# A change to a kernel

A Trainium2 kernel in raw Bass. Each change is traced through the code before it is run; then its result is given, and at the end why.

## The inputs

From the reference program:

~~~python
kernel_name = 'mk_dlrm_tower_d1_rec_r8_0800b3'
~~~

The reference program's inputs, by name, type and shape:

~~~text
r_dense_t: float32 [512, 256]
ids: int32 [512, 26]
tbl_0: float32 [1250, 64]
tbl_1: float32 [12500, 64]
tbl_2: float32 [12500, 64]
tbl_3: float32 [1250, 64]
tbl_4: float32 [1000, 64]
tbl_5: float32 [1000, 64]
tbl_6: float32 [12500, 64]
tbl_7: float32 [1250, 64]
tbl_8: float32 [1250, 64]
tbl_9: float32 [1250, 64]
tbl_10: float32 [1000, 64]
tbl_11: float32 [12500, 64]
tbl_12: float32 [1000, 64]
tbl_13: float32 [1000, 64]
tbl_14: float32 [1000, 64]
tbl_15: float32 [125000, 64]
tbl_16: float32 [1250, 64]
tbl_17: float32 [125000, 64]
tbl_18: float32 [1250, 64]
tbl_19: float32 [125000, 64]
tbl_20: float32 [12500, 64]
tbl_21: float32 [12500, 64]
tbl_22: float32 [1000, 64]
tbl_23: float32 [1000, 64]
tbl_24: float32 [12500, 64]
tbl_25: float32 [1000, 64]
W_top1: float32 [768, 512]
b_top1: float32 [512]
W_top2: float32 [512, 256]
b_top2: float32 [256]
W_top3: float32 [256, 1]
L0_rec_Wd: float32 [128, 256]
L0_rec_gd: float32 [128]
L0_rec_bd: float32 [128]
L0_rec_Ws: float32 [128, 64]
L0_rec_gs: float32 [128]
L0_rec_bs: float32 [128]
L0_rec_Wsi: float32 [32, 26]
L0_rec_gsi: float32 [32]
L0_rec_bsi: float32 [32]
L0_rec_Wl: float32 [512, 528]
L0_rec_gl: float32 [512]
L0_rec_bl: float32 [512]
~~~

## The kernel

This version passes the check below. Parts that the changes do not touch are left out, as marked.

~~~python
import numpy as np
import concourse.bass as bass
from concourse import mybir
from contextlib import ExitStack
BATCH = 512
N_SP = 26
D_SP = 64
E = 128
PROJ = 32
D_DENSE = 256
MAXD = 512
DIMS = 384
H1, H2 = 512, 256
EPS = 1e-5
P = 128
WAKE = 10
TILES = BATCH // P
HALF = P // 2
GROUPS = HALF * N_SP // P
CHUNKS = 4
EX = HALF // CHUNKS
SLOTS = 2 * EX // 4
COLS = EX * PROJ
# ... lines 24 to 28 left out
PAIR_CHUNKS = PROJ // 2 * PROJ // P
EXTRA = 2 + 2 * PROJ
GRAM = 2 + PROJ
DUP = PROJ // 2
ZB = 2 + (GRAM + DUP) * PROJ
def feature_pairs():
    k = 1 + np.arange(PAIR_CHUNKS)[:, None, None] * 4 + np.arange(4)[None, :, None]
    first = np.broadcast_to(np.arange(PROJ)[None, None, :], (PAIR_CHUNKS, 4, PROJ))
    return first.reshape(PAIR_CHUNKS, P), ((first + k) % PROJ).reshape(PAIR_CHUNKS, P), \
        np.broadcast_to(k, first.shape).reshape(PAIR_CHUNKS, P)
def example_order():
    order = np.zeros(P, np.int64)
    for b in range(P):
        half, m, i = b // HALF, b % HALF // EX, b % EX
# ... lines 43 to 49 stand in the diff
    with ctx:
        def sb(name, shape, dt=F32):
            return ctx.enter_context(nc.sbuf_tensor(name, shape, dt))
        def bank(name, cols=512):
# ... lines 54 to 59 left out
        A = sb("setup_a_sb", [P, setup_a.shape[1]])
        B = sb("setup_b_sb", [P, setup_b.shape[1]])
        a_at, b_at = [0], [0]
        def part(of, at, n):
            at[0] += n
            return of[:, at[0] - n:at[0]]
        ident = part(A, a_at, P)
        centre = part(A, a_at, P)
        same_half = part(A, a_at, P)
        ws2 = part(A, a_at, P)
        gs_row = part(A, a_at, E)
# ... lines 71 to 78 stand in the diff
        gl = part(B, b_at, 3)
        bl = part(B, b_at, 3)
        b1 = part(B, b_at, HT)
        b2 = part(B, b_at, H2 // P)
        w3 = part(B, b_at, H2 // P)
        gb = part(B, b_at, 4 * PAIR_CHUNKS).rearrange("p (w c) -> p w c", w=4)
        gb_x = part(B, b_at, 2)[0:PROJ, :]
        hot = part(B, b_at, 3 * PAIR_CHUNKS * EXTRA).rearrange("p (w c n) -> p w c n", w=3, c=PAIR_CHUNKS)
        hot_x = part(B, b_at, 2 * EXTRA)[0:PROJ, :].rearrange("p (w n) -> p w n", w=2)
# ... lines 88 to 104 stand in the diff
        m_sel = sb("m_sel", [P, PAIR_CHUNKS, EXTRA])
        m_tmp = sb("m_tmp", [P, PAIR_CHUNKS, EXTRA])
        m_x = sb("m_x", [PROJ, EXTRA])
        w1 = sb("w1", [P, 3, H1])
        w1_d = sb("w1_d", [P, 2, H1])
        w2 = sb("w2", [P, HT, H2])
        bias1 = sb("bias1", [P, HT])
# ... lines 112 to 114 left out
        xt = sb("xt", [P, BATCH])
        x_sq = sb("x_sq", [P, BATCH])
        x_std = sb("x_std", [P, BATCH])
        h1_dense = sb("h1_dense", [P, HT, BATCH])
        rows_t = sb("rows_t", [P, 4, P])
        prod = sb("prod", [P, 4, 2, D_SP])
# ... lines 121 to 127 stand in the diff
        y_inv = sb("y_inv", [P, 2 * EX])
        tok = sb("tok", [P, 2, 2 * EX, GRAM])
        grams = sb("grams", [P, GRAM, CHUNKS * SLOTS])
        zb = sb("zb", [P, ZB])
        zp = sb("zp", [P, PAIR_CHUNKS * P])
        zt = sb("zt", [P, PAIR_CHUNKS + 1, P])
        zc = sb("zc", [P, 4, P])
        z_sq = sb("z_sq", [P, 4, P])
        z_sum = sb("z_sum", [P, P])
        z_std = sb("z_std", [P, P])
        z_inv = sb("z_inv", [P, P])
        h1_pre = sb("h1_pre", [P, HT, P])
        h1 = sb("h1", [P, HT, P])
        h2 = sb("h2", [P, H2 // P, P])
        y_sb = sb("y_sb", [1, BATCH])
        p_rt = bank("p_rt")
        p_q = bank("p_q")
        p_mix = bank("p_mix")
        p_y = bank("p_y", 1024)
        p_g = bank("p_g")
        p_a = bank("p_a")
        p_b = bank("p_b")
        def sems(*names):
            return [ctx.enter_context(nc.semaphore(name)) for name in names]
        ids_in, a_in, b_in, wp_in, w1_in, w1_d_in, w2_in, dn_in = sems(
            "ids_in", "a_in", "b_in", "wp_in", "w1_in", "w1_d_in", "w2_in", "dn_in")
        ones_made, tok_ones_made, dve_step, idx_made = sems("ones_made", "tok_ones_made", "dve_step", "idx_made")
        ws_centred, col_sums, ws_ws, x_proj, x_var, x_squared, x_rooted, extra_done, bias_done = sems(
            "ws_centred", "col_sums", "ws_ws", "x_proj", "x_var", "x_squared", "x_rooted", "extra_done",
            "bias_done")
        wsi_ready, wsc_ready, quad_ready, wd_ready, proj_ready, shift_ready, select_ready, x_ready = sems(
            "wsi_ready", "wsc_ready", "quad_ready", "wd_ready", "proj_ready", "shift_ready", "select_ready", "x_ready")
        dense_done, dense_out, pair_means, extra_mean, pairs_ready, wf_ready, bias_ready, top_ready = sems(
            "dense_done", "dense_out", "pair_means", "extra_mean", "pairs_ready", "wf_ready", "bias_ready", "top_ready")
        bias_out, bias_turned, share_ready = sems("bias_out", "bias_turned", "share_ready")
        gathered = sems(*[f"gathered{m}" for m in range(CHUNKS)])
        rt_done, rt_out, q_done, prod_done, q_red, q_rooted, q_inverted, rows_scaled, mix_done, mix_out = sems(
            "rt_done", "rt_out", "q_done", "prod_done", "q_red", "q_rooted", "q_inverted", "rows_scaled",
            "mix_done", "mix_out")
        y_done, y_squared, y_red, y_rooted, y_inverted, tok_made, x_put, gram_done, gram_out = sems(
            "y_done", "y_squared", "y_red", "y_rooted", "y_inverted", "tok_made", "x_put", "gram_done", "gram_out")
        z_turned, zb_made, zt_done, zt_out, zc_done, zc_out, z_squared, z_summed, zvar_done, z_rooted = sems(
            "z_turned", "zb_made", "zt_done", "zt_out", "zc_done", "zc_out", "z_squared", "z_summed", "zvar_done",
            "z_rooted")
        z_inverted, h1_done, h1_scaled, h1_summed, h1_out, h2_done, h2_out, out_done, out_put, stored = sems(
# ... lines 173 to 175 left out
        def back(t, m, k):
            return (t, m - k) if k <= m else (t - 1, m - k + CHUNKS)
        def real(t, m=0):
            return not isinstance(t, int) or 0 <= t < TILES
        def n(t, m=0):
            return CHUNKS * t + m + 1
# ... lines 182 to 187 stand in the diff
            return (lo - EX * m) * PROJ, (hi - EX * m) * PROJ, lo - FIRST_EX[g], hi - FIRST_EX[g]
        @block.sync
        def _(sp):
            sp.dma_start(ids_sb[:, :, :], ids).then_inc(ids_in, 16)
            sp.dma_start(A[:, :], setup_a).then_inc(a_in, 16)
# ... lines 193 to 196 left out
            sp.dma_start(wp[:, :, :], w_pairs).then_inc(wp_in, 16)
            sp.dma_start(wx[:, :], w_dense_token).then_inc(wp_in, 16)
            sp.wait_ge(gathered[0], 32 * len(PAIRS[0]))
            for k in range(3):
                sp.dma_start(w1[:, k, :], w_top1[:, k, :]).then_inc(w1_in, 16)
            for k in range(HT // 2):
                sp.dma_start(w2[:, 2 * k:2 * k + 2, :], w_top2[:, 2 * k:2 * k + 2, :]).then_inc(w2_in, 16)
            sp.wait_ge(out_put, TILES)
            sp.dma_start(out, y_sb[:, :]).then_inc(stored, 16)
            sp.wait_ge(stored, 16)
        @block.gpsimd
        def _(pool):
# ... lines 209 to 213 left out
            for t in range(TILES):
                for m in range(CHUNKS):
                    if t:
                        pool.wait_ge(mix_done, n(t - 1, min(m + 1, CHUNKS - 1)))
# ... lines 218 to 225 left out
        def _(pe):
            pe.wait_ge(ones_made, 1)
            for _ in range(WAKE):
                pe.matmul(p_b[:, 0:P], ones[:, :], ones[:, :], start=True, stop=True)
            pe.wait_ge(a_in, 16)
# ... lines 231 to 237 stand in the diff
            pe.wait_ge(dn_in, 32)
            for k in range(2):
                mm = pe.matmul(p_a[:, :], wd[:, k, :], dn[:, k, :], start=(k == 0), stop=(k == 1))
            mm.then_inc(x_proj, 1)
            pe.wait_ge(x_squared, 1)
            pe.matmul(p_b[:, :], ones[:, :], x_sq[:, :], start=True, stop=True).then_inc(x_var, 1)
            def dense_share(h):
                at = {0: p_y[:, 0:BATCH], 1: p_y[:, BATCH:2 * BATCH], 2: p_g[:, :], 3: p_b[:, :]}[h]
# ... lines 246 to 248 left out
                for k in range(2):
                    mm = pe.matmul(at, w1_d[:, k, h * P:(h + 1) * P], dn[:, k, :], start=(k == 0), stop=(k == 1))
                mm.then_inc(dense_done, 1)
            def extra_weights(chunks):
                pe.wait_ge(select_ready, 1)
# ... lines 254 to 257 left out
                if PAIR_CHUNKS - 1 in chunks:
                    pe.matmul(p_b[0:EXTRA, :], m_x[:, :], wx[:, :], start=False, stop=True).then_inc(extra_done, 1)
            def top_bias():
                pe.wait_ge(dense_out, HT)
                pe.wait_ge(b_in, 16)
                pe.wait_ge(w1_in, 48)
                for k in range(3):
                    mm = pe.matmul(p_b[0:1, :], bl[:, k:k + 1], w1[:, k, :], start=(k == 0), stop=(k == 2))
                mm.then_inc(bias_done, 1)
            def turn_bias():
                pe.wait_ge(bias_out, 1)
                for h in range(HT):
                    mm = pe.matmul(p_b[:, h * P:(h + 1) * P], bias_row[:, h * P:(h + 1) * P], ones[0:1, :],
                                   start=True, stop=True)
                mm.then_inc(bias_turned, 1)
            def transpose_rows(t, m):
                pe.wait_ge(gathered[m], 32 * len(PAIRS[m]) * (t + 1))
                for i, g in enumerate(PAIRS[m]):
                    mm = pe.transpose(p_rt[:, i * P:(i + 1) * P],
                                      rows[:, g, :, :].rearrange("p h d -> p (h d)"), ident)
                mm.then_inc(rt_done, 1)
            def quad_rows(t, m):
                pe.wait_ge(rt_out, n(t, m))
                for i in range(len(PAIRS[m])):
                    mm = pe.matmul(p_q[:, i * P:(i + 1) * P], rows_t[:, i, :], quad[:, :], start=True, stop=True)
                mm.then_inc(q_done, 1)
            def mix_tables(t, m):
                pe.wait_ge(rows_scaled, n(t, m))
                for i, g in enumerate(NEEDS[m]):
                    lo, hi, j0, j1 = chunk_cols(g, m)
                    mm = pe.matmul(p_mix[:, lo:hi], rows[:, g, :, :].rearrange("p h d -> p (h d)"),
                                   proj[:, g, j0:j1, :], start=(i == 0), stop=(i == len(NEEDS[m]) - 1),
# ... lines 290 to 302 stand in the diff
                free_after(pe, gram_out, n(t, m) - 1)
                for b in range(2 * EX):
                    j, s = b % 4, (EX // 4) * (b // EX) + b % EX // 4
                    mm = pe.matmul(p_g[32 * j:32 * j + 32, s * GRAM:(s + 1) * GRAM], tok[:, m % 2, b, 2:GRAM],
# ... lines 307 to 349 stand in the diff
                if real(t):
                    transpose_rows(t, m)
                if m == 0 and isinstance(t, int) and t == 0:
                    dense_share(2)
                if m == 1 and real(t - 2):
                    feature_variance(t - 2)
                if real(*before):
                    mix_tables(*before)
                if m == 0 and real(t - 2):
                    interact(t - 2)
                if m == 2 and real(t - 2):
                    top2(t - 2)
                if real(t):
                    quad_rows(t, m)
                if m == 3 and real(t - 1):
                    turn_features(t - 1)
                if real(*third):
                    token_products(*third)
                if m == 1 and real(t - 2):
                    top1(t - 2)
                if m == 2 and real(t - 2):
                    top3(t - 2)
                if real(*before):
                    widen(*before)
            dense_share(0)
            pe.wait_ge(quad_ready, 1)
            pe.wait_ge(proj_ready, 1)
            dense_share(1)
            step(0, 0)
            dense_share(3)
            pe.wait_ge(dense_out, 2)
            pe.wait_ge(shift_ready, 1)
            step(0, 1)
            top_bias()
            pe.wait_ge(proj_ready, 2)
            step(0, 2)
            turn_bias()
            extra_weights([0, 1])
            step(0, 3)
            extra_weights([2, 3])
            step(1, 0)
            step(1, 1)
            step(1, 2)
            pe.wait_ge(x_ready, TILES)
            pe.wait_ge(wf_ready, 1)
            step(1, 3)
            pe.wait_ge(pairs_ready, PAIR_CHUNKS)
            pe.wait_ge(top_ready, 3)
            pe.wait_ge(w2_in, 32)
# ... lines 399 to 407 stand in the diff
            act.activation(q_std[:, 0, 0:1], eps, ACT.Sqrt)
            act.wait_ge(x_proj, 1)
            act.activation(x_sq[:, :], p_a[:, :], ACT.Square, scale=float(E) ** -0.5).then_inc(x_squared, 1)
            act.wait_ge(x_var, 1)
            act.activation(x_std[:, :], p_b[:, :], ACT.Sqrt, bias=eps).then_inc(x_rooted, 1)
            def rows_out(t, m):
                act.wait_ge(rt_done, n(t, m))
                w = len(PAIRS[m]) * P
# ... lines 416 to 422 stand in the diff
                act.activation(q_std[:, 0:k, :], q_var[:, 0:k, :], ACT.Sqrt, bias=eps).then_inc(q_rooted, 1)
            def gram_move(t, m):
                if m == 0:
                    free_after(act, zb_made, t)
                act.wait_ge(gram_done, n(t, m))
                act.activation(grams[:, :, m * SLOTS:(m + 1) * SLOTS].rearrange("p c s -> p s c"),
                               p_g[:, 0:SLOTS * GRAM].rearrange("p (s c) -> p s c", c=GRAM),
                               ACT.Copy).then_inc(gram_out, 1)
            def put_dense_token(t, m):
                if isinstance(t, int):
                    act.wait_ge(x_ready, t + 1)
                src = xt[:, bass.ds(t * P, P)].rearrange("p (j s) -> p s j", j=4)[:, m * SLOTS:(m + 1) * SLOTS, :]
                act.activation(tok[:, m % 2, :, 0].rearrange("p (s j) -> p s j", j=4), src, ACT.Copy)\
                    .then_inc(x_put, 1)
            def square(t, m):
                for half in range(2):
                    act.wait_ge(y_done, 2 * n(t, m) - 1 + half)
                    act.activation(sq[:, half * COLS:(half + 1) * COLS], p_y[:, half * COLS:(half + 1) * COLS],
                                   ACT.Square, scale=float(PROJ) ** -0.5).then_inc(y_squared, 1)
            def token_root(t, m):
                act.wait_ge(y_red, 2 * n(t, m))
                act.activation(y_std[:, :], y_var[:, :], ACT.Sqrt, bias=eps).then_inc(y_rooted, 1)
            def dense_move(h):
                act.wait_ge(dense_done, h + 1)
                at = {0: p_y[:, 0:BATCH], 1: p_y[:, BATCH:2 * BATCH], 2: p_g[:, :], 3: p_b[:, :]}[h]
                act.activation(h1_dense[:, h, :], at, ACT.Copy).then_inc(dense_out, 1)
            def centre_extra():
                act.wait_ge(extra_mean, 1)
                act.activation(wf[:, :], p_b[0:EXTRA, :], ACT.Identity, bias=less_mean_x).then_inc(wf_ready, 1)
            def scale_pairs(c):
                act.wait_ge(pair_means, 1)
                act.wait_ge(extra_done, 1)
                act.activation(wp[:, c, :], wp[:, c, :], ACT.Identity, bias=less_mean[:, c:c + 1],
                               scale=aa[:, c:c + 1]).then_inc(pairs_ready, 1)
# ... lines 457 to 493 stand in the diff
                    rows_out(t, m)
                if m == 0 and isinstance(t, int) and t == 0:
                    dense_move(2)
                if m == 1 and real(t - 2):
                    feature_root(t - 2)
                if real(*second):
                    token_root(*second)
                if real(*before):
                    mix_move(*before)
                if m == 0 and real(t - 2):
                    interactions_out(t - 2)
                if m == 2 and real(t - 2):
                    relu2(t - 2)
                if m == 3 and real(t - 1):
                    features_out(t - 1)
                if real(t):
                    row_root(t, m)
                if real(*third):
                    gram_move(*third)
                if m == 2 and real(t - 2):
                    outputs(t - 2)
                if between:
                    between()
                if real(*before):
                    put_dense_token(*before)
                    square(*before)
                if m == 1 and real(t - 2):
                    relu1(t - 2)
            dense_move(0)
            dense_move(1)
            step(0, 0)
# ... lines 525 to 542 stand in the diff
            def done(i):
                steps[0] += 1
                i.then_inc(dve_step, 1)
                dve.wait_ge(dve_step, steps[0])
            dve.memset(ones[:, :], 1.0).then_inc(ones_made, 1)
            dve.memset(tok[:, :, :, 1], 1.0)
            dve.memset(zb[:, 0:1], 0.0)
            done(dve.memset(zb[:, 1:2], 1.0))
            dve.wait_ge(a_in, 16)
            mean_t, mean_r = small[0:N_SP, 0:1], small[:, 8:8 + GROUPS]
            done(dve.tensor_reduce(mean_t, wsi_t, AX.X, ALU.add))
            done(dve.tensor_scalar(mean_t, mean_t, 1.0 / PROJ, None, ALU.mult))
# ... lines 555 to 561 stand in the diff
            done(dve.tensor_scalar(mean_d, mean_d, 1.0 / E, None, ALU.mult))
            dve.tensor_tensor(wd[:, :, :], wd[:, :, :], mean_d.unsqueeze(2).broadcast_to([P, 2, E]),
                              ALU.subtract).then_inc(wd_ready, 1)
            done(dve.tensor_reduce(mean_r, wsi_rows, AX.X, ALU.add))
            done(dve.tensor_scalar(mean_r, mean_r, 1.0 / PROJ, None, ALU.mult))
            done(dve.tensor_tensor(wsi_rows, wsi_rows, mean_r.unsqueeze(2).broadcast_to([P, GROUPS, PROJ]),
                                   ALU.subtract))
            def make_proj(g0, g1):
                wide = [P, g1 - g0, SPAN, PROJ]
# ... lines 571 to 595 stand in the diff
                done(dve.reciprocal(xt[:, at], x_std[:, at]))
                done(dve.tensor_tensor(xt[:, at], xt[:, at], p_a[:, at], ALU.mult))
                dve.tensor_scalar(xt[:, at], xt[:, at], gd, bd, ALU.mult, ALU.add).then_inc(x_ready, 1)
            def selectors():
                dve.wait_ge(b_in, 16)
                dve.tensor_tensor(ac, gb[:, 0, :], gb[:, 3, :], ALU.mult)
# ... lines 602 to 610 left out
                dve.scalar_tensor_tensor(out=m_x[:, :], in0=hot_x[:, 1, :], scalar=gb_x[:, 1:2], in1=m_x[:, :],
                                         op0=ALU.mult, op1=ALU.add).then_inc(select_ready, 1)
            def pair_sums(chunks):
# ... lines 614 to 616 left out
                if PAIR_CHUNKS - 1 in chunks:
                    done(i)
                    dve.scalar_tensor_tensor(out=less_mean, in0=row_sum, scalar=-1.0 / MAXD, in1=aa, op0=ALU.mult,
                                             op1=ALU.mult).then_inc(pair_means, 1)
            def extra_sums():
                dve.wait_ge(extra_done, 1)
                done(dve.tensor_reduce(row_sum_x, p_b[0:EXTRA, :], AX.X, ALU.add))
                dve.tensor_scalar(less_mean_x, row_sum_x, -1.0 / MAXD, None, ALU.mult).then_inc(extra_mean, 1)
# ... lines 625 to 628 left out
            def scale_rows(t, m):
                k, g0 = len(PAIRS[m]), PAIRS[m][0]
                here = rows[:, g0:g0 + k, :, :]
                dve.wait_ge(q_done, n(t, m))
                dve.tensor_tensor(prod[:, 0:k, :, :], p_q[:, 0:k * P].rearrange("p (g h d) -> p g h d", h=2, d=D_SP),
                                  here, ALU.mult).then_inc(prod_done, 1)
                dve.wait_ge(prod_done, n(t, m))
                dve.tensor_reduce(q_var[:, 0:k, :], prod[:, 0:k, :, :], AX.X, ALU.add).then_inc(q_red, 1)
# ... lines 637 to 639 left out
                dve.tensor_tensor(here, here, q_inv[:, 0:k, :].unsqueeze(3).broadcast_to([P, k, 2, D_SP]),
                                  ALU.mult).then_inc(rows_scaled, 1)
            def token_variance(t, m):
                for half in range(2):
                    dve.wait_ge(y_squared, 2 * n(t, m) - 1 + half)
                    dve.tensor_reduce(y_var[:, half * EX:(half + 1) * EX],
                                      sq[:, half * COLS:(half + 1) * COLS].rearrange("p (b q) -> p b q", q=PROJ),
                                      AX.X, ALU.add).then_inc(y_red, 1)
            def make_tokens(t, m):
                dve.wait_ge(y_rooted, n(t, m))
                dve.reciprocal(y_inv[:, :], y_std[:, :]).then_inc(y_inverted, 1)
                dve.wait_ge(y_inverted, n(t, m))
                free_after(dve, gram_done, n(t, m) - 2)
                for half in range(2):
                    b = slice(half * EX, (half + 1) * EX)
                    dve.tensor_tensor(tok[:, m % 2, b, 2:GRAM],
                                      p_y[:, half * COLS:(half + 1) * COLS].rearrange("p (b q) -> p b q", q=PROJ),
                                      y_inv[:, b].unsqueeze(2).broadcast_to([P, EX, PROJ]), ALU.mult)\
                        .then_inc(tok_made, 1)
            def features(t):
                dve.wait_ge(gram_out, n(t, CHUNKS - 1))
                free_after(dve, zt_done, t)
                dve.transpose(zb[:, 2:2 + GRAM * PROJ], grams[:, :, :].rearrange("p c s -> p (c s)"))\
                    .then_inc(z_turned, 1)
                dve.wait_ge(z_turned, 2 * t + 1)
                at = 2 + GRAM * PROJ
                dve.tensor_copy(zb[:, at:at + DUP * PROJ], zb[:, 2 + 2 * PROJ:2 + (2 + DUP) * PROJ])\
                    .then_inc(z_turned, 1)
                dve.wait_ge(z_turned, 2 * t + 2)
                base = zb[:, EXTRA + PROJ:EXTRA + PROJ + 1]
                diagonals = bass.AP(base.tensor, base.offset, [base.ap[0], [PROJ, PROJ // 2], [PROJ + 1, PROJ]])
                dve.tensor_copy(zp[:, :].rearrange("p (k q) -> p k q", q=PROJ), diagonals).then_inc(zb_made, 1)
            def sum_squares(t):
                dve.wait_ge(z_squared, t + 1)
                dve.tensor_reduce(z_sum[:, :], z_sq[:, :, :].rearrange("p o b -> p b o"), AX.X, ALU.add)\
                    .then_inc(z_summed, 1)
            def invert_deviation(t):
# ... lines 677 to 686 stand in the diff
                    .then_inc(h1_summed, 1)
            def step(t, m, between=None):
                before, second = (back(t, m, k) for k in (1, 2))
                if real(*second):
                    make_tokens(*second)
                if m == 1 and real(t - 2):
                    invert_deviation(t - 2)
                if real(t):
                    scale_rows(t, m)
                if m == 0 and real(t - 2):
                    sum_squares(t - 2)
                if m == 1 and real(t - 2):
                    first_layer(t - 2)
                if m == 2 and real(t - 1):
                    features(t - 1)
                if between:
                    between()
                if real(*before):
                    token_variance(*before)
            dve.wait_ge(b_in, 16)
            selectors()
            step(0, 0)
            dense_token(0)
            step(0, 1, lambda: make_proj(LAST_OF[0] + 1, GROUPS))
            pair_sums([0, 1])
            step(0, 2, lambda: finish_bias())
# ... lines 713 to 728 stand in the diff
    x = {k: np.asarray(v) for k, v in inputs.items()}
    tables = [x[f"tbl_{k}"] for k in range(N_SP)]
    table = np.concatenate(tables, axis=0)
    starts = np.cumsum([0] + [t.shape[0] for t in tables[:-1]]).astype(np.int32)
# ... lines 733 to 737 left out
        return np.ascontiguousarray(np.concatenate(out, axis=1))
# ... lines 739 to 741 left out
    of_table, of_example = flat % N_SP, flat // N_SP
    offsets = np.tile(starts[of_table].T, (1, 2))
    ids = x["ids"].reshape(TILES, 2 * GROUPS, P).transpose(2, 0, 1)
    ids = np.ascontiguousarray(np.concatenate([ids, offsets[:, None, :]], axis=1)).astype(np.int32)
    wsi, ws = x["L0_rec_Wsi"], x["L0_rec_Ws"]
# ... lines 747 to 758 stand in the diff
    twice = (k == PROJ // 2) & (first >= PROJ // 2)
    wl_t = x["L0_rec_Wl"].T
    w_pairs = wl_t[i * (i - 1) // 2 + j]
    w_pairs[twice] = 0
    w_pairs = np.ascontiguousarray(w_pairs.transpose(1, 0, 2))
# ... lines 764 to 778 left out
    w1 = x["W_top1"]
    w1, w1_dense = (w.reshape(-1, P, H1).transpose(1, 0, 2) for w in (w1[:DIMS], w1[MAXD:]))
    w2 = x["W_top2"].reshape(H1 // P, P, H2).transpose(1, 0, 2)
# ... lines 782 to 797 left out
~~~

## The check

Each version is built for the chip and then run in the instruction-level simulator with its race detector on. The run must end, and the outputs must be finite and agree with the reference within bounds. A version can fail by a data race, a semaphore race, a deadlock, NaN or inf, wrong values, a read of memory that it has not written, or a refusal by the build. The simulator fills memory that was never written with NaN and refuses most reads of bytes that still belong to an earlier tile. The race detector takes semaphore waits and drains, with what follows from them, as order. Queue order serves between TensorE's matmuls and transposes, except in the row-tile case below; on another engine it does not order a compute instruction's write after an earlier compute instruction's read, whatever the distance. It also counts as data races, when nothing orders them, two engines on one PSUM bank and 32-partition quadrant, reads included; two matmuls from different row tiles of one tiling mode into one bank and quadrant; and two Pool instructions in which different Q7 cores both read or both write the same 16 partitions, the cores being counted from each operand's start partition. A wait on an engine's compute instruction covers its earlier compute instructions. Most reads of SBUF or PSUM bytes last written under another tensor's name are refused, padding included.

## Change 1, to the kernel above

~~~diff
--- before.py
+++ after.py
@@ -43,7 +43,7 @@
         order[32 * (i % 4) + SLOTS * m + (EX // 4) * half + i // 4] = b
     return order
 def dlrm_tower(nc, table, ids, setup_a, setup_b, w_pairs, w_dense_token, w_top1, w_top1_dense, w_top2, dense, w_dense, out):
-    F32, BF16, I32 = mybir.dt.float32, mybir.dt.bfloat16, mybir.dt.int32
+    F32, I32 = mybir.dt.float32, mybir.dt.int32
     ALU, ACT, AX = mybir.AluOpType, mybir.ActivationFunctionType, mybir.AxisListType
     HT = H1 // P
     ctx = ExitStack()
@@ -71,8 +71,7 @@
         wsi_rows = part(A, a_at, GROUPS * PROJ).rearrange("p (g q) -> p g q", g=GROUPS)
         own = part(A, a_at, GROUPS * SPAN).rearrange("p (g j) -> p g j", g=GROUPS)
         wsi_t = part(A, a_at, PROJ)[0:N_SP, :]
-        bs_row = part(A, a_at, E)[0:9, :]
-        pick = part(A, a_at, 6)[0:9, :]
+        bs_row = part(A, a_at, E)[D_SP:D_SP + 1, :]
         eps = part(A, a_at, 1)
         gd = part(B, b_at, 1)
         bd = part(B, b_at, 1)
@@ -88,17 +87,13 @@
         ones = sb("ones", [P, P])
         quad = sb("quad", [P, P])
         wsc = sb("wsc", [P, P])
-        ws_g = sb("ws_g", [P, E])
+        ws_g = sb("ws_g", [D_SP + 1, E])
         proj = sb("proj", [P, GROUPS, SPAN, PROJ])
-        shift_l = sb("shift_l", [9, E], BF16)
-        shift_r = sb("shift_r", [9, EX, PROJ], BF16)
         wsi_c = sb("wsi_c", [N_SP, PROJ])
         small = sb("small", [P, 64])
         ac, ca, cc, aa = (small[:, 32 + 4 * k:36 + 4 * k] for k in range(4))
         row_sum, less_mean = small[:, 48:52], small[:, 52:56]
         row_sum_x, less_mean_x = small[0:EXTRA, 56:57], small[0:EXTRA, 57:58]
-        split = sb("split", [9, 2, E + PROJ])
-        split_h = sb("split_h", [9, 3, E + PROJ], BF16)
         wp = sb("wp", [P, PAIR_CHUNKS, MAXD])
         wx = sb("wx", [PROJ, MAXD])
         wf = sb("wf", [EXTRA, MAXD])
@@ -121,7 +116,7 @@
         q_var = sb("q_var", [P, 4, 2])
         q_std = sb("q_std", [P, 4, 2])
         q_inv = sb("q_inv", [P, 4, 2])
-        mix = sb("mix", [P, COLS])
+        mix = sb("mix", [D_SP + 1, 2, EX, PROJ])
         sq = sb("sq", [P, 2 * COLS])
         y_var = sb("y_var", [P, 2 * EX])
         y_std = sb("y_std", [P, 2 * EX])
@@ -182,6 +177,9 @@
         def free_after(eng, sem, count):
             if not isinstance(count, int) or count > 0:
                 eng.wait_ge(sem, count)
+        def banks(t):
+            last = isinstance(t, int) and t == TILES - 1
+            return (p_mix, p_rt) if last else (p_a, p_b)
         def chunk_cols(g, m):
             lo = max(FIRST_EX[g], EX * m)
             hi = min((P * g + P - 1) // N_SP, EX * m + EX - 1) + 1
@@ -231,7 +229,8 @@
             pe.matmul(p_rt[:, 0:P], centre, ws2, start=True, stop=True)
             pe.matmul(p_rt[:, P:2 * P], ws2, centre, start=True, stop=True).then_inc(ws_centred, 1)
             pe.wait_ge(wsi_ready, 1)
-            pe.matmul(p_q[0:9, 0:PROJ], ones[0:N_SP, 0:9], wsi_c[:, :], start=True, stop=True).then_inc(col_sums, 1)
+            pe.matmul(p_q[D_SP:D_SP + 1, 0:PROJ], ones[0:N_SP, 0:1], wsi_c[:, :], start=True, stop=True)\
+                .then_inc(col_sums, 1)
             pe.wait_ge(wsc_ready, 1)
             pe.matmul(p_mix[:, 0:P], wsc[:, :], wsc[:, :], start=True, stop=True).then_inc(ws_ws, 1)
             pe.wait_ge(wd_ready, 1)
@@ -290,13 +289,12 @@
                                    skip_group_check=True)
                 mm.then_inc(mix_done, 1)
             def widen(t, m):
-                pe.wait_ge(mix_out, n(t, m))
                 for half in range(2):
+                    pe.wait_ge(mix_out, 2 * n(t, m) - 1 + half)
                     free_after(pe, tok_made, 2 * n(t, m) - 3 + half)
-                    o = p_y[:, half * COLS:(half + 1) * COLS]
-                    r = slice(half * D_SP, (half + 1) * D_SP)
-                    pe.matmul(o, ws_g[r, :], mix[r, :], start=True, stop=False)
-                    pe.matmul(o, shift_l[:, :], shift_r[:, :, :], start=False, stop=True).then_inc(y_done, 1)
+                    pe.matmul(p_y[:, half * COLS:(half + 1) * COLS], ws_g[:, :],
+                              mix[:, half, :, :].rearrange("p b q -> p (b q)"), start=True, stop=True)\
+                        .then_inc(y_done, 1)
             def token_products(t, m):
                 pe.wait_ge(tok_made, 2 * n(t, m))
                 pe.wait_ge(x_put, n(t, m))
@@ -307,43 +305,49 @@
                                    tok[:, m % 2, b, :], start=True, stop=True)
                 mm.then_inc(gram_done, 1)
             def turn_features(t):
+                to, to_b = banks(t)
                 pe.wait_ge(zb_made, t + 1)
                 free_after(pe, out_put, t)
-                pe.transpose(p_b[0:EXTRA, 0:P], zb[:, 0:EXTRA], ident)
-                pe.matmul(p_b[0:1, 0:P], ones[:, 0:1], xt[:, bass.ds(t * P, P)], start=True, stop=True)
+                pe.transpose(to_b[0:EXTRA, 0:P], zb[:, 0:EXTRA], ident)
+                pe.matmul(to_b[0:1, 0:P], ones[:, 0:1], xt[:, bass.ds(t * P, P)], start=True, stop=True)
                 for c in range(PAIR_CHUNKS):
-                    mm = pe.transpose(p_a[:, c * P:(c + 1) * P], zp[:, c * P:(c + 1) * P], ident)
+                    mm = pe.transpose(to[:, c * P:(c + 1) * P], zp[:, c * P:(c + 1) * P], ident)
                 mm.then_inc(zt_done, 1)
             def interact(t):
+                to, _ = banks(t)
                 pe.wait_ge(zt_out, t + 1)
                 for o in range(4):
                     for c in range(PAIR_CHUNKS):
-                        pe.matmul(p_a[:, o * P:(o + 1) * P], wp[:, c, o * P:(o + 1) * P], zt[:, c, :],
+                        pe.matmul(to[:, o * P:(o + 1) * P], wp[:, c, o * P:(o + 1) * P], zt[:, c, :],
                                   start=(c == 0), stop=False)
-                    mm = pe.matmul(p_a[:, o * P:(o + 1) * P], wf[:, o * P:(o + 1) * P],
+                    mm = pe.matmul(to[:, o * P:(o + 1) * P], wf[:, o * P:(o + 1) * P],
                                    zt[0:EXTRA, PAIR_CHUNKS, :], start=False, stop=True)
                 mm.then_inc(zc_done, 1)
             def feature_variance(t):
+                _, to_b = banks(t)
                 pe.wait_ge(z_summed, t + 1)
-                pe.matmul(p_b[:, 0:P], ones[:, :], z_sum[:, :], start=True, stop=True).then_inc(zvar_done, 1)
+                pe.matmul(to_b[:, 0:P], ones[:, :], z_sum[:, :], start=True, stop=True).then_inc(zvar_done, 1)
             def top1(t):
+                to, _ = banks(t)
                 pe.wait_ge(zc_out, t + 1)
                 for h in range(HT):
                     for k in range(3):
-                        mm = pe.matmul(p_a[:, h * P:(h + 1) * P], w1[:, k, h * P:(h + 1) * P], zc[:, k, :],
+                        mm = pe.matmul(to[:, h * P:(h + 1) * P], w1[:, k, h * P:(h + 1) * P], zc[:, k, :],
                                        start=(k == 0), stop=(k == 2))
                 mm.then_inc(h1_done, 1)
             def top2(t):
+                _, to_b = banks(t)
                 pe.wait_ge(h1_out, t + 1)
                 for o in range(H2 // P):
                     for k in range(HT):
-                        mm = pe.matmul(p_b[:, o * P:(o + 1) * P], w2[:, k, o * P:(o + 1) * P], h1[:, k, :],
+                        mm = pe.matmul(to_b[:, o * P:(o + 1) * P], w2[:, k, o * P:(o + 1) * P], h1[:, k, :],
                                        start=(k == 0), stop=(k == HT - 1))
                 mm.then_inc(h2_done, 1)
             def top3(t):
+                to, _ = banks(t)
                 pe.wait_ge(h2_out, t + 1)
                 for k in range(H2 // P):
-                    mm = pe.matmul(p_a[0:1, 0:P], w3[:, k:k + 1], h2[:, k, :], start=(k == 0), stop=(k == 1))
+                    mm = pe.matmul(to[0:1, 0:P], w3[:, k:k + 1], h2[:, k, :], start=(k == 0), stop=(k == 1))
                 mm.then_inc(out_done, 1)
             def step(t, m):
                 before, third = back(t, m, 1), back(t, m, 3)
@@ -399,9 +403,23 @@
             with pe.Fori(2, TILES) as t:
                 for m in range(CHUNKS):
                     step(t, m)
-            for t in range(TILES, TILES + 2):
-                for m in range(3 if t > TILES else CHUNKS):
-                    step(t, m)
+            t, u = TILES - 1, TILES - 2
+            mix_tables(t, 3)
+            token_products(t, 1)
+            widen(t, 3)
+            token_products(t, 2)
+            interact(u)
+            token_products(t, 3)
+            feature_variance(u)
+            top1(u)
+            turn_features(t)
+            interact(t)
+            top2(u)
+            feature_variance(t)
+            top1(t)
+            top3(u)
+            top2(t)
+            top3(t)
         @block.scalar
         def _(act):
             act.wait_ge(a_in, 16)
@@ -416,7 +434,9 @@
                 act.activation(rows_t[:, 0:len(PAIRS[m]), :], p_rt[:, 0:w], ACT.Copy).then_inc(rt_out, 1)
             def mix_move(t, m):
                 act.wait_ge(mix_done, n(t, m))
-                act.activation(mix[:, :], p_mix[:, :], ACT.Copy).then_inc(mix_out, 1)
+                for half in range(2):
+                    act.activation(mix[0:D_SP, half, :, :].rearrange("p b q -> p (b q)"),
+                                   p_mix[half * D_SP:(half + 1) * D_SP, :], ACT.Copy).then_inc(mix_out, 1)
             def row_root(t, m):
                 act.wait_ge(q_red, n(t, m))
                 k = len(PAIRS[m])
@@ -457,37 +477,41 @@
             def bias_move():
                 act.wait_ge(bias_done, 1)
                 act.activation(bias_row[:, :], p_b[0:1, :], ACT.Copy).then_inc(bias_out, 1)
-            def add_bias(blocks):
+            def add_bias(h):
                 act.wait_ge(bias_ready, 1)
-                for h in blocks:
-                    act.activation(h1_dense[:, h, :], h1_dense[:, h, :], ACT.Identity, bias=bias1[:, h:h + 1])\
-                        .then_inc(share_ready, 1)
+                act.activation(h1_dense[:, h, :], h1_dense[:, h, :], ACT.Identity, bias=bias1[:, h:h + 1])\
+                    .then_inc(share_ready, 1)
             def scale_top(k):
                 act.wait_ge(bias_done, 1)
                 act.activation(w1[:, k, :], w1[:, k, :], ACT.Copy, scale=gl[:, k:k + 1]).then_inc(top_ready, 1)
             def features_out(t):
+                to, to_b = banks(t)
                 act.wait_ge(zt_done, t + 1)
-                act.activation(zt[:, 0:PAIR_CHUNKS, :], p_a[:, :], ACT.Copy)
-                act.activation(zt[0:EXTRA, PAIR_CHUNKS, :], p_b[0:EXTRA, 0:P], ACT.Copy).then_inc(zt_out, 1)
+                act.activation(zt[:, 0:PAIR_CHUNKS, :], to[:, :], ACT.Copy)
+                act.activation(zt[0:EXTRA, PAIR_CHUNKS, :], to_b[0:EXTRA, 0:P], ACT.Copy).then_inc(zt_out, 1)
             def interactions_out(t):
+                to, _ = banks(t)
                 act.wait_ge(zc_done, t + 1)
-                act.activation(zc[:, :, :], p_a[:, :], ACT.Copy).then_inc(zc_out, 1)
+                act.activation(zc[:, :, :], to[:, :], ACT.Copy).then_inc(zc_out, 1)
                 act.wait_ge(zc_out, t + 1)
                 act.activation(z_sq[:, :, :], zc[:, :, :], ACT.Square, scale=float(MAXD) ** -0.5).then_inc(z_squared, 1)
             def feature_root(t):
+                _, to_b = banks(t)
                 act.wait_ge(zvar_done, t + 1)
-                act.activation(z_std[:, :], p_b[:, 0:P], ACT.Sqrt, bias=eps).then_inc(z_rooted, 1)
+                act.activation(z_std[:, :], to_b[:, 0:P], ACT.Sqrt, bias=eps).then_inc(z_rooted, 1)
             def relu1(t):
                 act.wait_ge(h1_summed, t + 1)
                 act.activation(h1[:, :, :], h1_pre[:, :, :], ACT.Relu).then_inc(h1_out, 1)
             def relu2(t):
+                _, to_b = banks(t)
                 act.wait_ge(h2_done, t + 1)
                 for o in range(H2 // P):
-                    i = act.activation(h2[:, o, :], p_b[:, o * P:(o + 1) * P], ACT.Relu, bias=b2[:, o:o + 1])
+                    i = act.activation(h2[:, o, :], to_b[:, o * P:(o + 1) * P], ACT.Relu, bias=b2[:, o:o + 1])
                 i.then_inc(h2_out, 1)
             def outputs(t):
+                to, _ = banks(t)
                 act.wait_ge(out_done, t + 1)
-                act.activation(y_sb[:, bass.ds(t * P, P)], p_a[0:1, 0:P], ACT.Copy).then_inc(out_put, 1)
+                act.activation(y_sb[:, bass.ds(t * P, P)], to[0:1, 0:P], ACT.Copy).then_inc(out_put, 1)
             def step(t, m, between=None):
                 before, second, third = (back(t, m, k) for k in (1, 2, 3))
                 if real(t):
@@ -525,18 +549,34 @@
             step(0, 1, lambda: dense_move(3))
             bias_move()
             step(0, 2, lambda: scale_top(0))
-            step(0, 3, lambda: [scale_top(k) for k in (1, 2)])
-            step(1, 0, lambda: [scale_pairs(c) for c in (0, 1)])
-            step(1, 1, lambda: [scale_pairs(c) for c in (2, 3)])
-            centre_extra()
-            step(1, 2, lambda: add_bias([0, 1]))
-            step(1, 3, lambda: add_bias([2, 3]))
+            step(0, 3, lambda: [scale_top(1), scale_top(2), add_bias(0)])
+            step(1, 0, lambda: [scale_pairs(0), scale_pairs(1)])
+            step(1, 1, lambda: [scale_pairs(2), add_bias(1)])
+            step(1, 2, lambda: [scale_pairs(3), centre_extra()])
+            step(1, 3, lambda: [add_bias(2), add_bias(3)])
             with act.Fori(2, TILES) as t:
                 for m in range(CHUNKS):
                     step(t, m)
-            for t in range(TILES, TILES + 2):
-                for m in range(3 if t > TILES else CHUNKS):
-                    step(t, m)
+            t, u = TILES - 1, TILES - 2
+            token_root(t, 2)
+            mix_move(t, 3)
+            gram_move(t, 1)
+            put_dense_token(t, 3)
+            square(t, 3)
+            gram_move(t, 2)
+            token_root(t, 3)
+            interactions_out(u)
+            gram_move(t, 3)
+            feature_root(u)
+            features_out(t)
+            relu1(u)
+            interactions_out(t)
+            relu2(u)
+            feature_root(t)
+            outputs(u)
+            relu1(t)
+            relu2(t)
+            outputs(t)
         @block.vector
         def _(dve):
             steps = [0]
@@ -555,7 +595,7 @@
             dve.tensor_scalar(wsi_c[:, :], wsi_t, mean_t, None, ALU.subtract).then_inc(wsi_ready, 1)
             dve.wait_ge(ws_centred, 1)
             dve.tensor_copy(wsc[:, :], p_rt[:, 0:P]).then_inc(wsc_ready, 1)
-            dve.tensor_tensor(ws_g[:, :], p_rt[:, P:2 * P], gs_row, ALU.mult)
+            dve.tensor_tensor(ws_g[0:D_SP, :], p_rt[0:D_SP, P:2 * P], gs_row[0:D_SP, :], ALU.mult)
             dve.wait_ge(dn_in, 32)
             mean_d = small[:, 24:26]
             done(dve.tensor_reduce(mean_d, wd[:, :, :], AX.X, ALU.add))
@@ -571,25 +611,14 @@
                 dve.tensor_tensor(proj[:, g0:g1, :, :], wsi_rows[:, g0:g1, :].unsqueeze(2).broadcast_to(wide),
                                   own[:, g0:g1, :].unsqueeze(3).broadcast_to(wide), ALU.mult).then_inc(proj_ready, 1)
             make_proj(0, LAST_OF[0] + 1)
-            dve.wait_ge(col_sums, 1)
-            dve.tensor_copy(split[:, 0, 0:E], bs_row)
-            done(dve.tensor_copy(split[:, 0, E:E + PROJ], p_q[0:9, 0:PROJ]))
             dve.wait_ge(ws_ws, 1)
             dve.tensor_tensor(quad[:, :], p_mix[:, 0:P], same_half, ALU.mult).then_inc(quad_ready, 1)
-            done(dve.tensor_copy(split_h[:, 0, :], split[:, 0, :]))
-            done(dve.tensor_tensor(split[:, 1, :], split[:, 0, :], split_h[:, 0, :], ALU.subtract))
-            done(dve.tensor_copy(split_h[:, 1, :], split[:, 1, :]))
-            done(dve.tensor_tensor(split_h[:, 2, :], split[:, 1, :], split_h[:, 1, :], ALU.subtract))
-            for lo, hi, at in ((0, E, 0), (E, E + PROJ, 3)):
-                here = split[:, 0, lo:hi]
-                done(dve.tensor_scalar(here, split_h[:, 0, lo:hi], pick[:, at:at + 1], None, ALU.mult))
-                for k in (1, 2):
-                    done(dve.scalar_tensor_tensor(out=here, in0=split_h[:, k, lo:hi],
-                                                  scalar=pick[:, at + k:at + k + 1], in1=here,
-                                                  op0=ALU.mult, op1=ALU.add))
-            dve.tensor_copy(shift_l[:, :], split[:, 0, 0:E])
-            dve.tensor_copy(shift_r[:, :, :], split[:, 0, E:E + PROJ].unsqueeze(1).broadcast_to([9, EX, PROJ]))\
-                .then_inc(shift_ready, 1)
+            dve.tensor_copy(ws_g[D_SP:D_SP + 1, :], bs_row)
+            dve.wait_ge(col_sums, 1)
+            for half in range(2):
+                i = dve.tensor_copy(mix[D_SP:D_SP + 1, half, :, :],
+                                    p_q[D_SP:D_SP + 1, 0:PROJ].unsqueeze(1).broadcast_to([1, EX, PROJ]))
+            i.then_inc(shift_ready, 1)
             def dense_token(t):
                 at = slice(t * P, (t + 1) * P)
                 dve.wait_ge(x_rooted, 1)
@@ -677,10 +706,11 @@
                 dve.wait_ge(z_rooted, t + 1)
                 dve.reciprocal(z_inv[:, :], z_std[:, :]).then_inc(z_inverted, 1)
             def first_layer(t):
+                to, _ = banks(t)
                 dve.wait_ge(z_inverted, t + 1)
                 dve.wait_ge(h1_done, t + 1)
                 free_after(dve, h1_out, t)
-                dve.tensor_tensor(h1_pre[:, :, :], p_a[:, :].rearrange("p (h b) -> p h b", h=HT),
+                dve.tensor_tensor(h1_pre[:, :, :], to[:, :].rearrange("p (h b) -> p h b", h=HT),
                                   z_inv[:, :].unsqueeze(1).broadcast_to([P, HT, P]), ALU.mult).then_inc(h1_scaled, 1)
                 dve.wait_ge(h1_scaled, t + 1)
                 dve.tensor_tensor(h1_pre[:, :, :], h1_pre[:, :, :], h1_dense[:, :, bass.ds(t * P, P)], ALU.add)\
@@ -713,16 +743,24 @@
             pair_sums([2, 3])
             step(0, 3, lambda: dense_token(1))
             step(1, 0, lambda: dense_token(2))
-            step(1, 1, lambda: extra_sums())
-            step(1, 2, lambda: dense_token(3))
+            step(1, 1, lambda: [dense_token(3), extra_sums()])
+            step(1, 2)
             step(1, 3)
             dve.wait_ge(share_ready, HT)
             with dve.Fori(2, TILES) as t:
                 for m in range(CHUNKS):
                     step(t, m)
-            for t in range(TILES, TILES + 2):
-                for m in range(2 if t > TILES else CHUNKS):
-                    step(t, m)
+            t, u = TILES - 1, TILES - 2
+            make_tokens(t, 2)
+            token_variance(t, 3)
+            make_tokens(t, 3)
+            sum_squares(u)
+            features(t)
+            invert_deviation(u)
+            first_layer(u)
+            sum_squares(t)
+            invert_deviation(t)
+            first_layer(t)
 def kernel(**inputs):
     import concourse.bacc as bacc
     from concourse.bass_utils import run_bass_kernel_spmd
@@ -747,12 +785,9 @@
     eye = np.eye(P, dtype=np.float32)
     half_of = np.arange(P) // D_SP
     own = (of_example.T[:, :, None] == np.array(FIRST_EX)[None, :, None] + np.arange(SPAN)).astype(np.float32)
-    pick = np.zeros((9, 6), np.float32)
-    for i in range(9):
-        pick[i, i // 3] = pick[i, 3 + i % 3] = 1
     setup_a = cols(eye, eye - np.float32(1 / P), (half_of[:, None] == half_of) / np.float32(E),
                    np.concatenate([ws, ws], axis=1), np.broadcast_to(x["L0_rec_gs"], (P, E)),
-                   wsi.T[of_table.T], own, wsi.T, np.broadcast_to(x["L0_rec_bs"], (9, E)), pick,
+                   wsi.T[of_table.T], own, wsi.T, np.broadcast_to(x["L0_rec_bs"], (P, E)),
                    np.full((P, 1), EPS, np.float32))
     first, second, k = feature_pairs()
     i, j = np.maximum(first, second) + 1, np.minimum(first, second) + 1
~~~

### Trace

1. The hunks in order.
- `BF16` goes.
- `bs_row` becomes a one-row view at partition 64, and `pick` goes.
- `ws_g` becomes [65, 128]; `shift_l`, `shift_r`, `split` and `split_h` go.
- `mix` becomes [65, 2, 16, 32].
- `banks(t)` gives `(p_mix, p_rt)` for integer t = 3, else `(p_a, p_b)`.
- The column-sum matmul goes to `p_q[64:65, 0:32]`.
- `widen` becomes one K = 65 matmul per half, with `mix_out` counted twice per step.
- The feature and top functions use `banks(t)`.
- The PE, ACT and DVE tails after the loops are written out by hand.
- `mix_move` becomes two copies; `add_bias` takes one block; ACT and DVE start-up calls move.
- The DVE set-up drops the split chain and fills `ws_g` row 64 and `mix` row 64 after `quad_ready`.
- The host arrays follow.

2. Are the new operands legal? `p_q[64:65, 0:32]` starts at column tile 64, with K = 26 at partition 0. `bs_row`, `ws_g[64:65]`, `mix[64:65]` and `p_q[64:65]` all start at 64. The ACT copy from `p_mix[64:128]` to `mix[0:64]` starts at quadrant boundaries on both sides and has one input. The half of `p_y` is 512 fp32, one bank. The moving operand `mix[:, half]` is [65, 512]. These close.

3. Is every byte of the K = 65 matmul written? `ws_g` rows 0..63 come from `ws_g[0:D_SP, :]`, and row 64 from `bs_row`. `mix` rows 0..63 come from `mix_move`, and row 64, both halves, from the loop that ends in `shift_ready`. PE waits `shift_ready` before `step(0, 1)`, where the first `widen(0, 0)` stands; that wait also covers the earlier DVE writes of `ws_g`. No NaN arises here.

4. Values: is the shift the same? Row 64 adds bs[e] times the column sum of the centred Wsi, which is what the nine bf16 split products approximated before. The fp32 form is at least as exact.

5. `mix_out` counts: `widen(0,0)` has n = 1 and waits 1, then 2; `widen(1,0)` has n = 5 and waits 9, 10; `widen(3,3)` has n = 16 and waits 31, 32. ACT gives two per step. Can `mix_move(0,1)` overwrite `mix` while `widen(0,0)` reads it? It waits `mix_done` 2, which PE issues after `widen(0,0)`, and a wait on an engine's compute instruction covers its earlier compute instructions. `p_mix` is rewritten only after `widen` has waited for both copies. Closed.

6. The moved read of `p_q`. DVE now runs:
`dve.wait_ge(ws_ws, 1)`, then `quad` with `.then_inc(quad_ready, 1)`, then `dve.wait_ge(col_sums, 1)`, then two `tensor_copy` reading `p_q[D_SP:D_SP + 1, 0:PROJ]`, the last with `.then_inc(shift_ready, 1)`.
Before, the copy out of `p_q` was closed by `done(...)` ahead of `quad_ready`, so `quad_ready` covered it. Who writes `p_q` next? `quad_rows(0, 0)` writes `p_q[:, i * P:(i + 1) * P]` from i = 0, columns 0..127 on all partitions, and so covers row 64, columns 0..31.

7. What orders that write after the two reads? PE runs `dense_share(0)`, `wait_ge(quad_ready, 1)`, `wait_ge(proj_ready, 1)`, `dense_share(1)`, `step(0, 0)`. The `quad_ready` increment belongs to an instruction ahead of the reads. `proj_ready` 1 comes from `make_proj(0, LAST_OF[0] + 1)`, also ahead. Inside `step(0, 0)`, `transpose_rows` waits `gathered[0]`, and `quad_rows` waits `rt_out` 1 from ACT's `rows_out(0,0)`. ACT before that waits `a_in`, a load's count, and `x_proj`, `x_var`, `dense_done` and `rt_done`, all PE counts. `pe.wait_ge(shift_ready, 1)` comes only after `step(0, 0)` and `dense_share(3)`.

8. Could an unseen line carry the order? The pool start (209 to 213) and three lines of `dense_share` are left out. The printed DVE stream places no increment other than `shift_ready` between the reads and `selectors()`. So only a `shift_ready` wait or a later DVE count could order them, and the late `shift_ready` wait in PE suggests neither is there. The pair is a DVE read and a PE write on bank `p_q`, quadrant 2, unordered. In time the gather probably delays the write past the read, so the values stay right, but between two engines the detector counts order only from waits and drains, with what follows from them. The Trainium skill's PSUM page asks for a semaphore guard by bank and quadrant between TensorE and VectorE; there is none here. That is a finding.

9. The tails. In `turn_features(t)` the line `free_after(pe, out_put, t)` stays; with t = 3 it waits `out_put` ≥ 3. The loops cover tiles 2 and 3 and run `outputs(0)` and `outputs(1)`, so `out_put` is 2. The third comes from ACT's `outputs(u)`, u = 2, which waits `out_done` 3, from PE's `top3(u)`. The PE tail is `... top1(u)`, `turn_features(t)`, `interact(t)`, `top2(u)`, `...`, `top3(u)`. PE therefore waits for a count that its own later instruction feeds: a hang at the tail on every schedule. Earlier, `top3(2)` stood at (4, 2), before `turn_features(3)` at (4, 3).

10. Remaining places. `p_rt` and `p_mix` are free for tile 3: `quad_rows(3,3)` waits `rt_out` 16 and `widen(3,3)` waits `mix_out` 32. `add_bias` still gives four `share_ready`; `scale_pairs` still gives four `pairs_ready`, before the PE wait. In the start-up, `extra_sums` runs after `dense_token(3)`, and ACT's `centre_extra` comes one step later. These hold.

11. Weighing. There are two faults: an unordered read and write of `p_q` in the first step of tile 0, and a PE self-wait on `out_put` after the loop. Both are independent of timing, given a detector that reasons from waits. The race is met at the first `quad_rows`, long before the tail. The forecast is a data race on `p_q`; the hang follows only if the race goes unreported or a left-out wait orders it.

Verdict before the run: it fails with a data race (chance of passing: 2 in 100).

### Result

The version failed with a data race.

~~~text
PsumBankConflict: PSUM bank conflict (core 0): PE WRITE(p_q) and the earlier DVE READ(p_q) both use PSUM bank 1, partitions 64-95, and nothing orders them: the earlier instruction is DVE instruction #20 and engine PE is only synchronized with DVE instructions through #17.
Prior Instruction I-1773 : DVE TensorCopy out=[dt.float32@mix_set+66048:[[1024, 1], [1, 512]]] in=[dt.float32@p_q_set+32768:[[512, 1], [0, 16], [1, 32]]]  update:S[shift_ready]++1
Current Instruction I-441 :  PE Matmult wait:S[rt_out]>=1 out=[dt.float32@p_q_set:[[512, 128], [1, 128]]] in=[dt.float32@quad_set:[[128, 128], [1, 128]], dt.float32@rows_t_set:[[512, 128], [1, 128]]] start_tensor_calc=True stop_tensor_calc=True tile_size=(128, 128) tile_position=(0, 0) 
~~~

## Trying a fix

Steps 6 to 8 found this fault. DVE #20, whose `shift_ready` increment follows its read, is the half-1 copy out of `p_q`. PE reaches only #17 before `quad_rows(0, 0)` rewrites bank 1, partitions 64-95. Moving the `shift_ready` wait ahead of `step(0, 0)` covers both copies. Step 9's `out_put` self-wait needs mending too.

~~~diff
--- before.py
+++ after.py
@@ -308,5 +308,6 @@
                 to, to_b = banks(t)
                 pe.wait_ge(zb_made, t + 1)
-                free_after(pe, out_put, t)
+                if to is p_a:
+                    free_after(pe, out_put, t)
                 pe.transpose(to_b[0:EXTRA, 0:P], zb[:, 0:EXTRA], ident)
                 pe.matmul(to_b[0:1, 0:P], ones[:, 0:1], xt[:, bass.ds(t * P, P)], start=True, stop=True)
@@ -380,8 +381,8 @@
             pe.wait_ge(proj_ready, 1)
             dense_share(1)
+            pe.wait_ge(shift_ready, 1)
             step(0, 0)
             dense_share(3)
             pe.wait_ge(dense_out, 2)
-            pe.wait_ge(shift_ready, 1)
             step(0, 1)
             top_bias()
~~~

`shift_ready` needs only `col_sums` and `ws_ws`, issued earlier by PE, so the earlier wait closes no cycle. The last tile writes `p_mix` and `p_rt`, whose readers `mix_out` 32 and `rt_out` 16 already cover, so it needs no `out_put` wait; tiles in `p_a` and `p_b` keep theirs. The main risk is another fault in the handwritten tails, but their printed counts close, so a pass is likely. Chance of passing: 86 in 100.

The patched version passed the check.

The run confirms that the patched version passes in the simulator; it was not run on a chip. The patch cures both faults, though neither hunk was run alone. It also makes `transpose_rows(0, 0)` wait for the two copies, though only `quad_rows(0, 0)` writes `p_q`. By the code, filling row 64 ahead of `quad_ready` would serve too; that was not run. "needs only `col_sums` and `ws_ws`" is false: DVE also waits `a_in`, `ws_centred` and `dn_in`, all needed for `quad_ready` already.

## Why change 1 failed

The rule is in the check and the Trainium skill's PSUM page: accesses of two engines to one bank and quadrant need a semaphore between them. In the original kernel the copy out of `p_q` was closed by `done(...)` ahead of `quad_ready`, which covered it.

A chip has the same gap: by the PSUM page, overlap raises `PSUM_COLLISION`, and the colliding read mostly gets wrong data. Whether the gather delays the write enough there was not run.

The trace in hindsight. Steps 6 to 8 decided the result and hold. Step 8 rested partly on left-out lines (the pool start and part of `dense_share`); the message settles that doubt by placing the read beyond what PE is synchronized with. Its remark that the gather "probably delays the write" is a guess, not run.

The second fault, step 9, holds in the code, but the failing run stopped before it. The patched version lacks it, since `if to is p_a:` skips that wait for tile 3. No run showed the hang itself.

To carry over. When a change moves a PSUM read behind the increment that used to cover it, find the next access to that bank and quadrant by another engine and check that a wait at or before it there reaches, directly or through other engines, the read or a later compute instruction or drain of the reading engine. When a loop tail is reordered by hand, check that no increment a kept wait counts depends on an instruction that its own engine issues after the wait.
